# A change to a kernel

A Trainium2 kernel in raw Bass. Each change is traced through the code before it is run; then its result is given, and at the end why.

## The inputs

The reference program's inputs, by name, type and shape:

~~~text
x: float32 [12500, 64]
src: int32 [412500]
dst: int32 [412500]
edge_weight1: float32 [412500, 1]
L0_gnn_W1: float32 [64, 64]
L0_gnn_b1: float32 [64]
L0_gnn_W2: float32 [64, 64]
L0_gnn_b2: float32 [64]
L1_gnn_eW1: float32 [129, 128]
L1_gnn_eb1: float32 [128]
L1_gnn_eW2: float32 [128, 128]
L1_gnn_eb2: float32 [128]
L1_gnn_nW1: float32 [192, 128]
L1_gnn_nb1: float32 [128]
L1_gnn_nW2: float32 [128, 64]
L1_gnn_nb2: float32 [64]
~~~

## The kernel

This version passes the check below. Parts that the changes do not touch are left out, as marked.

~~~python
import concourse.bass as bass
from concourse import mybir
from contextlib import ExitStack
N_NODES = 12500
N_EDGES = 412500
P = 128
NB = 100
ROWS = NB * P
TI = 3224
LAST = N_EDGES - 127 * TI
PAD = 98 * P
EP = TI * P
ND = 99
NBK = 98
F = 64
HID = 128
NCH = 49
# ... lines 18 to 23 stand in the diff
PIECE = 7
NPC = 7
NSLOT = 4
PW = PIECE * 512
BLK = 98
W3 = 3 * F + 1
UNITS = [list(range(NU * g // NGR, NU * (g + 1) // NGR)) for g in range(NGR)]
EPI = 12
MOST = 16.5
def gnn_kernel(nc, x, src, dst, ew, W1, b1, W2, b2, eW1, eb1, eW2, eb2, nW1, nb1, nW2, nb2, out):
# ... lines 34 to 42 left out
    with root:
        def sem(name):
            return root.enter_context(nc.semaphore(name))
        s_mark = sem("s_mark")
# ... lines 47 to 49 left out
        def past(e, s, v):
            if not isinstance(v, int) or v > 0:
                e.wait_ge(s, v)
        def sbt(ctx, name, shape, dt):
            return ctx.enter_context(nc.sbuf_tensor(name, shape, dt))
# ... lines 55 to 78 left out
        iota = sbt(root, "iota", [P, P], fp32)
        iof1 = sbt(root, "iof1", [P, P], fp32)
        idb = sbt(root, "idb", [P, P], bf16)
        iot1 = sbt(root, "iot1", [P, 256], bf16)
# ... lines 83 to 93 left out
        s_w = sem("s_w")
        sm = {n: sbt(root, f"ln_{n}", [P, NB], fp32) for n in ("m", "v")}
        class Norm:
            def __init__(self, name):
                self.steps, self.root, self.n = sem(f"n_{name}"), sem(f"r_{name}"), 0
            def vector(self, e, X, sq, to=None):
                to = Hn if to is None else to
                def link(ins):
                    self.n += 1
                    ins.then_inc(self.steps, 1)
                    e.wait_ge(self.steps, self.n)
# ... lines 105 to 113 left out
            def scalar(self, e):
                e.wait_ge(self.steps, 5)
                e.activation(sm["m"][:, :], sm["v"][:, :], ACT.Sqrt, bias=eps[:, 0:1], scale=1.0 / F).then_inc(self.root, 1)
        def load_x(e, X, s):
            e.dma_start(X[:, 0:97, :], x[0:97 * P, :].rearrange("(b p) f -> p b f", p=P)).then_inc(s, 16)
            e.dma_start(X[0:N_NODES - 97 * P, 97, :], x[97 * P:N_NODES, :]).then_inc(s, 16)
        def load_edges(e, t, a, s):
            for p, n in ((0, 112), (112, 15)):
                e.dma_start(t[p:p + n, 0:TI], a[p * TI:(p + n) * TI].rearrange("(p t) -> p t", t=TI)).then_inc(s, 16)
            e.dma_start(t[127:128, 0:LAST], a[127 * TI:N_EDGES].rearrange("(a t) -> a t", a=1)).then_inc(s, 16)
# ... lines 124 to 144 left out
        GB = 4
        NG = NB // GB
        def bc(t, n):
            return t[:, :].unsqueeze(1).to_broadcast([P, GB, n])
        class Linear:
            def __init__(self, name):
                self.turned, self.copied, self.made, self.out = (sem(f"{name}_{k}") for k in ("t", "tc", "m", "o"))
# ... lines 152 to 172 left out
            def scalar(self, e, call):
                b = call * NG
                for g in range(NG):
# ... lines 176 to 178 left out
                    e.activation(self.hT[g % 2][:, :, :].rearrange("p j n -> p (j n)"), self.pt[g % 2][0:F, :], ACT.Copy).then_inc(self.copied, 1)
            def vector(self, e, call, n, finish):
                b = call * NG
                for g in range(NG):
                    e.wait_ge(self.made, b + g + 1)
                    finish(e, g, self.po[g % 2][:, 0:GB * n].rearrange("p (j n) -> p j n", n=n)).then_inc(self.out, 1)
# ... lines 185 to 197 left out
                    def _(e):
                        lin.scalar(e, call)
                    @block.vector
                    def _(e):
                        lin.vector(e, call, w.shape[1], finish)
# ... lines 203 to 234 stand in the diff
                    load_edges(e, E["d"], dst, s_ld)
                    with nc.allow_non_contiguous_dma(reason="127 elements"):
                        e.dma_start(E["d"][0:127, TI:TI + 1], dst[TI:].rearrange("(a n) -> a n", a=1)[0:1, 0:126 * TI + 1:TI].rearrange("a n -> n a")).then_inc(s_ld, 16)
                    load_edges(e, E["s"], src, s_ld)
# ... lines 239 to 245 stand in the diff
                @block.vector
                def _(e):
                    e.memset(E["d"][:, :], PAD).then_inc(s_c, 1)
# ... lines 249 to 258 stand in the diff
                        nonlocal n
# ... lines 260 to 290 stand in the diff
                           allow_small_or_imprecise_dtypes=True).then_inc(s_fill, 1)
                    e.memset(ones[:, :], 1.0)
                    e.memset(onef[:, :], 1.0)
                    e.iota(iot1[:, :], pattern=[[1, 256]], base=1, channel_multiplier=0, allow_small_or_imprecise_dtypes=True)
                    e.memset(idn[:, :], 0.0).then_inc(s_fill, 1)
                    e.wait_ge(s_fill, 2)
                    e.affine_select(out=idn[:, :], in_=idn[:, :], compare_op=ALU.not_equal, fill=1.0, base=0,
                                    pattern=[[-1, P]], channel_multiplier=1).then_inc(s_fill, 1)
                    e.wait_ge(s_fill, 3)
                    e.tensor_copy(idb[:, :], idn[:, :])
                    e.iota(pio[:, :], pattern=[[P, 2]], base=1, channel_multiplier=1, allow_small_or_imprecise_dtypes=True)
# ... lines 302 to 308 stand in the diff
                        def link(ins):
                            kn[0] += 1
                            ins.then_inc(s_k, 1)
                            e.wait_ge(s_k, kn[0])
                        e.wait_ge(s_km, 1)
                        link(e.tensor_copy(cum[:, :], pk[:, 0:NCH + 1]))
                        link(e.scalar_tensor_tensor(lo[:, :], cum[:, :], -1.0, cum[:, 0:1].to_broadcast([P, NCH + 1]), ALU.mult, ALU.add))
                        link(e.tensor_tensor(gap[:, 0:NCH], lo[:, 1:NCH + 1], lo[:, 0:NCH], ALU.subtract))
# ... lines 317 to 322 left out
                    def _(e):
                        e.matmul(pk[:, 0:NCH + 1], lhsT=onef[:, :], rhs=cum[:, :], start=True, stop=True)
                        e.matmul(pk[:, 256:257], lhsT=onef[:, :], rhs=bad[:, :], start=True, stop=True).then_inc(s_km, 1)
# ... lines 326 to 332 left out
        with tz:
            T3af = sbt(tz, "T3a", [P, BLK * W3], bf16)
            T3a = T3af[:, :].rearrange("p (b f) -> p b f", f=W3)
            lx = ExitStack()
            with lx:
                X = sbt(lx, "X0", [P, NB, F], fp32)
                l_x, l_s = sem("l_x"), sem("l_s")
                norm = Norm("a")
# ... lines 341 to 351 stand in the diff
                        ns = [1]
                        def link(ins):
                            ns[0] += 1
                            ins.then_inc(l_s, 1)
                            e.wait_ge(l_s, ns[0])
                        split3(link, e, T3a, Hn[:, 0:BLK, :], X[:, 0:BLK, :])
# ... lines 358 to 360 left out
            p1 = ExitStack()
            with p1:
                RB = [sbt(p1, f"RB{n}", [P, 2, PIECE, 512], fp8) for n in range(NSLOT)]
                gs = sbt(p1, "rows_of", [P, NU], fp32)
# ... lines 365 to 370 stand in the diff
                dli = sbt(p1, "dli", [P, P], i32)
                sdf = sbt(p1, "sdf", [P, 2, P], fp32)
                sdr = sbt(p1, "sdr", [P, 2, P], bf16)
                wf = sbt(p1, "wf", [P, P], fp32)
                wr = sbt(p1, "wr", [P, P], fp32)
                w3 = sbt(p1, "w3", [P, 3, P], bf16)
                OU = [sbt(p1, f"OU{n}", [P, 2, 3 * P], bf16) for n in range(5)]
                ld = sbt(p1, "ld", [P, 3, TC], fp32)
                pl = sbt(p1, "pl", [P, 2, TC], fp32)
                kd = sbt(p1, "kd", [P, TC], fp32)
                ddc = sbt(p1, "ddc", [P, 1], fp32)
                rk = sbt(p1, "rk", [P, TC], fp32)
# ... lines 383 to 391 left out
                TD = sbt(p1, "TD", [P, 2 * W3], bf16)
                raw = sbt(p1, "raw", [P, 2, W3], fp32)
                et = sbt(p1, "et", [P, 2, F], fp32)
                eq = sbt(p1, "eq", [P, 2], fp32)
                E3 = sbt(p1, "E3", [P, 2, W3], bf16)
                R = [pst(p1, f"R1{n}") for n in range(2)]
                S = pst(p1, "S1")
                HP = pst(p1, "HP1")
                PS = [pst(p1, f"PS{n}", n=1024) for n in range(2)]
# ... lines 401 to 407 stand in the diff
                TR = 260
                d_st = [sem(f"c_dst{n}") for n in range(NSLOT)]
                def uses(n, c):
                    return c * 2 + n // NSLOT if n % NSLOT < 3 else c * 1
                with nc.Block() as block:
# ... lines 413 to 423 left out
                    def _(e):
# ... lines 425 to 444 left out
                        def rows(c):
                            e.wait_ge(a_w, c * NAW + 3)
                            e.dma_start(bk[:, :, DS(c * P, P)], sdr[0:BLK, :, :]).then_inc(d_bk, 16)
                            e.dma_start(dgk[DS(c * 2, 2), :, :, :].rearrange("k q x n -> (k q) x n"), sdr[BLK:KEYS, :, :]).then_inc(d_bk, 16)
                            e.wait_ge(v_f, c * NVF + 8)
                            e.dma_start(wk[:, :, DS(c * P, P)], w3[0:BLK, :, :]).then_inc(d_bk, 16)
                            e.dma_start(dgw[DS(c * 2, 2), :, :, :].rearrange("k q x n -> (k q) x n"), w3[BLK:KEYS, :, :]).then_inc(d_bk, 16)
# ... lines 452 to 460 left out
                        e.wait_ge(d_bk, 64 * NCH)
                    @block.tensor
                    def _(e):
                        def ranks(i, g):
# ... lines 465 to 470 left out
                            e.matmul(b[:, 0:GT * KEYS], lhsT=Ui[:, :], rhs=w.rearrange("p t k -> p (t k)"), start=True, stop=True)
                            if g:
                                e.matmul(b[:, 0:GT * KEYS], lhsT=last[:, :], rhs=cb[(g - 1) % 2][:, :].unsqueeze(1).to_broadcast([P, GT, KEYS]),
                                         start=False, stop=True, skip_group_check=True)
                            for k in range(GT - 1):
                                m = GT - 1 - k
                                ins = e.matmul(b[:, (k + 1) * KEYS:GT * KEYS], lhsT=ones[:, :], rhs=w[:, k:k + 1, :].to_broadcast([P, m, KEYS]),
                                               start=False, stop=True, skip_group_check=True)
                            ins.then_inc(p_r, 1)
# ... lines 480 to 485 stand in the diff
                                ins = e.matmul(S[0:KEYS, 0:2 * P], lhsT=OHf[g % 2][:, k, :], rhs=LH[g % 2][:, k, :],
                                               start=g == 0 and k == 0, stop=g == NGR - 1 and k == GT - 1)
                            ins.then_inc(p_s, 1)
                        def turned(i):
                            e.wait_ge(v_f, i * NVF + 5)
                            e.wait_ge(a_w, i * NAW + 2)
                            e.transpose(S[:, TR:TR + KEYS], sdf[0:KEYS, 0, :], idn[0:KEYS, 0:KEYS])
                            e.transpose(S[:, TR + KEYS:TR + 2 * KEYS], sdf[0:KEYS, 1, :], idn[0:KEYS, 0:KEYS]).then_inc(p_tr, 1)
# ... lines 494 to 511 left out
                        def sums(i, u):
                            if u > 1:
                                wait_here(e, a_u, i * NU + (u + 1))
                            else:
                                e.wait_ge(a_u, i * NU + (u + 1))
                                past(e, a_h, i)
                                e.matmul(HP[:, 0:2 * W3], lhsT=ones[:, :], rhs=zero[:, :], start=True, stop=True)
                            n, k = divmod(u - 1, PIECE)
                            for x_ in range(2):
                                for h in range(2):
                                    at = x_ * 256 + h * P
                                    ins = e.matmul(HP[:, h * W3:(h + 1) * W3], lhsT=RB[n % NSLOT][:, 0, k, at:at + P],
                                                   rhs=T3a[:, 2 * (u - 1) + x_, :], start=False, stop=True, skip_group_check=True)
                            ins.then_inc(p_h, 1)
# ... lines 526 to 541 left out
                        def turn(i, rank, unit, before):
                            for g in range(NGR):
                                us = UNITS[g] if unit else []
# ... lines 545 to 566 left out
                        for u in (47, 48, 49):
                            sums(NCH - 1, u)
                        selves(NCH - 1)
                    @block.scalar
                    def _(e):
                        def count(i, g):
                            v = i * NGR + g
                            e.wait_ge(p_r, v + 1)
                            e.activation(cb[g % 2][:, :], R[g % 2][:, (GT - 1) * KEYS:GT * KEYS], ACT.Copy).then_inc(a_c, 1)
                        def widen(i, g):
# ... lines 577 to 582 stand in the diff
                            e.activation(w3[0:KEYS, 0, :], S[0:KEYS, P:2 * P], ACT.Copy).then_inc(a_w, 1)
                            e.activation(wf[0:KEYS, :], S[0:KEYS, P:2 * P], ACT.Copy).then_inc(a_w, 1)
                            e.wait_ge(v_f, c * NVF + 5)
                            e.activation(sdr[0:KEYS, :, :], sdf[0:KEYS, :, :], ACT.Copy).then_inc(a_w, 1)
                        def keep(i, u):
                            c = i - 1
                            e.wait_ge(p_u, c * NU + (u + 1))
                            if u == 0:
                                past(e, v_dg, c)
                                e.activation(scc[:, :], PS[0][:, 0:2], ACT.Copy).then_inc(a_u, 1)
                                return
                            n, k = divmod(u - 1, PIECE)
                            if u == 1:
                                past(e, v_gs, c * 2)
                            if u == NU // 2:
                                past(e, v_gs, c * 2 + 1)
                            if k == 0:
                                past(e, d_st[n % NSLOT], uses(n, c) * 48)
                                if n >= NSLOT:
                                    e.wait_ge(p_h, c * NU + PIECE * (n - NSLOT + 1))
                                else:
                                    past(e, p_h, c * NU - NU + PIECE * (n + NSLOT + 1 if n < 3 else n + 1))
                            e.sem_inc(s_mark, 1)
                            e.activation(RB[n % NSLOT][:, :, k, :], PS[u % 2][:, :].rearrange("p (a w) -> p a w", a=2), ACT.Copy,
                                         accum_out=gs[:, u:u + 1], saturate=False).then_inc(a_u, 1)
                        def result(c):
                            e.wait_ge(p_h, c * NU + NU)
                            past(e, v_ep, c * EPI)
                            e.activation(raw[:, :, :].rearrange("p h w -> p (h w)"), HP[:, 0:2 * W3], ACT.Copy).then_inc(a_h, 1)
                        def turn(i, rank, unit, before):
                            for g in range(NGR):
                                if unit and g == 0:
                                    record(i - 1)
                                if rank:
                                    widen(i, g)
                                    if g + 1 < NGR:
# ... lines 619 to 629 stand in the diff
                        with e.Fori(2, NCH) as i:
                            turn(i, True, True, True)
                        turn(NCH, False, True, True)
                        result(NCH - 1)
                    @block.vector
                    def _(e):
# ... lines 636 to 640 left out
                        def keys(i):
                            e.wait_ge(d_ld, i * 16 + 16)
                            e.wait_ge(v_key, i * 2 + 2)
                            past(e, v_oh, i * NGR)
                            e.tensor_scalar(kd[:, :], ld[:, 0, :], ddc[:, 0:1], None, ALU.subtract).then_inc(v_key, 1)
                            e.wait_ge(v_key, i * 2 + 3)
# ... lines 647 to 652 stand in the diff
                            past(e, p_s, i * NGR + (g + 1 - NGR))
                            for k in range(GT):
                                ins = e.tensor_scalar(OH[:, g * GT + k, :], iot1[:, 0:KEYS], kd[:, g * GT + k:g * GT + k + 1], None, ALU.is_equal)
                            ins.then_inc(v_oh, 1)
                        def ranks(i, g):
                            e.wait_ge(a_c, i * NGR + (g + 1))
                            past(e, v_rk, i * NGR + g)
                            for k in range(GT):
                                t = g * GT + k
                                ins = e.tensor_tensor_reduce(out=rj[:, k, :], in0=R[g % 2][:, k * KEYS:(k + 1) * KEYS], in1=OH[:, t, :],
                                                             scale=1.0, scalar=0.0, op0=ALU.mult, op1=ALU.add, accum_out=rk[:, t:t + 1])
                            ins.then_inc(v_rk, 1)
# ... lines 665 to 671 stand in the diff
                                                          ALU.is_equal, ALU.mult)
                            ins.then_inc(v_lh, 1)
                        def filled(i):
                            K = KEYS
                            e.wait_ge(p_s, i * NGR + NGR)
                            past(e, v_f, i * NVF)
                            past(e, d_bk, i * 64)
                            past(e, p_tr, i)
                            e.tensor_copy(vi[0:K, :], S[0:K, 0:P]).then_inc(v_f, 1)
                            e.wait_ge(v_f, i * NVF + 1)
                            e.tensor_scalar(sli[0:K, :], vi[0:K, :], 8, None, ALU.arith_shift_right).then_inc(v_f, 1)
                            e.tensor_scalar(dli[0:K, :], vi[0:K, :], 255, None, ALU.bitwise_and).then_inc(v_f, 1)
                            e.wait_ge(v_f, i * NVF + 3)
                            e.tensor_copy(sdf[0:K, 0, :], sli[0:K, :]).then_inc(v_f, 1)
                            e.scalar_tensor_tensor(sdf[0:K, 1, :], sli[0:K, :], 1.0, dli[0:K, :], ALU.min, ALU.add).then_inc(v_f, 1)
                        def sorted_(i):
                            e.wait_ge(p_tr, i + 1)
# ... lines 689 to 692 left out
                            e.tensor_copy(SBall[:, DS(i * KEYS, KEYS)], SBk[:, 0:KEYS]).then_inc(v_sa, 1)
                        def parts(i):
                            e.wait_ge(a_w, i * NAW + 2)
                            e.tensor_tensor(wr[0:KEYS, :], wf[0:KEYS, :], w3[0:KEYS, 0, :], ALU.subtract).then_inc(v_f, 1)
                            e.wait_ge(v_f, i * NVF + 6)
                            e.tensor_copy(w3[0:KEYS, 1, :], wr[0:KEYS, :]).then_inc(v_f, 1)
                            e.wait_ge(v_f, i * NVF + 7)
                            e.tensor_tensor(w3[0:KEYS, 2, :], wr[0:KEYS, :], w3[0:KEYS, 1, :], ALU.subtract).then_inc(v_f, 1)
                        def fullest(i):
                            e.wait_ge(a_c, i * NGR + NGR)
                            e.wait_ge(v_mx, i + 1)
                            e.tensor_tensor(mx[:, :], mx[:, :], cb[(NGR - 1) % 2][:, :], ALU.max).then_inc(v_mx, 1)
                        def unit(i, u):
# ... lines 706 to 772 left out
                        def turn(i, rank, unit_, before):
                            for g in range(NGR):
                                us = UNITS[g] if unit_ else []
# ... lines 776 to 822 left out
                        e.tensor_scalar(eq[:, 0:1], eq[:, 0:1], P + 0.5, None, ALU.is_ge).then_inc(v_key, 1)
                        e.tensor_scalar(eq[:, 1:2], eq[:, 1:2], MOST, None, ALU.is_ge).then_inc(v_key, 1)
                        e.wait_ge(v_key, nm + 4)
                        e.tensor_tensor(flag[:, :], flag[:, :], eq[:, 0:1], ALU.add).then_inc(v_key, 1)
                        e.wait_ge(v_key, nm + 5)
                        e.tensor_tensor(flag[:, :], flag[:, :], eq[:, 1:2], ALU.add).then_inc(v_key, 1)
# ... lines 829 to 843 left out
            with hx:
# ... lines 845 to 854 left out
                h_l = [sem(f"h_l{n}") for n in range(NPC)]
                h_p, h_g, h_d, h_e = (sem(f"h_{n}") for n in "pgde")
# ... lines 857 to 860 left out
                def dense(name, mat, tin, k, count, parts):
                    W = W3 if count else 3 * F
                    tin3 = tin.rearrange("p (b f) -> p b f", f=W3)
                    h_v = sem(f"h_v{name}")
# ... lines 865 to 867 left out
                    with cx:
                        ps = [pst(cx, f"hp{name}{n}") for n in range(2)]
                        with nc.Block() as block:
                            @block.sync
                            def _(e):
                                def turn(i):
                                    for n in range(NPC):
                                        past(e, h_p, i * NPC + (b_p + n + 1 - NPC))
                                        for part, v in mat(i, n):
                                            e.dma_start(RG[part, n, :].bitcast(bf16), v).then_inc(h_l[n], 16)
# ... lines 878 to 958 left out
                with nc.Block() as block:
                    @block.vector
                    def _(e):
                        nf = [6]
                        def link(ins):
                            nf[0] += 1
                            ins.then_inc(l_s, 1)
                            e.wait_ge(l_s, nf[0])
# ... lines 967 to 972 left out
        X = sbt(root, "X", [P, NB, F], fp32)
# ... lines 974 to 977 left out
        s_wb = sem("s_wb")
        with nc.Block() as block:
            @block.sync
            def _(e):
                e.wait_ge(l_s, 13)
                load_x(e, X, l_x)
                e.wait_ge(l_s, 18)
# ... lines 985 to 988 left out
            def _(e):
                e.memset(X[:, :, :], 0.0).then_inc(l_s, 1)
                nw = 13
                def link(ins):
                    nonlocal nw
                    nw += 1
                    ins.then_inc(l_s, 1)
                    e.wait_ge(l_s, nw)
# ... lines 997 to 1002 left out
                e.wait_ge(l_x, 64)
                e.tensor_tensor(X[:, :, :], X[:, :, :], acc64, ALU.add).then_inc(l_s, 1)
                e.wait_ge(l_s, 19)
# ... lines 1006 to 1008 left out
        with gx:
            g_bar, g_ld, g_st, g_v = sem("g_bar"), sem("g_ld"), sem("g_st"), sem("g_v")
            q_i, q_b, q_t, q_e, q_m, q_a = v_oh, v_rk, v_lh, v_un, p_r, p_s
            q_g, q_o, q_w = ([sem(f"g_{n}{m}") for m in range(8)] for n in "gow")
# ... lines 1013 to 1037 left out
            with nc.Block() as block:
# ... lines 1039 to 1148 left out
                def _(e):
                    with e.If(taken(e)):
# ... lines 1151 to 1162 left out
                        def link(ins):
                            nonlocal ng
                            ng += 1
                            ins.then_inc(g_v, 1)
                            e.wait_ge(g_v, ng)
                        for n, (fr, to) in enumerate(HOPS):
                            with e.Fori(0, G8) as j:
                                for m in range(8):
# ... lines 1171 to 1177 left out
                                    e.tensor_scalar(gS[:, :], gT[:, 0:P], gf[:, 0:1], None, ALU.is_equal).then_inc(q_e, 1)
                                    e.wait_ge(q_m, j * 8 + (m + 1))
                                    e.wait_ge(q_o[m], j * 16 + (n * G8 * 16 + 16))
                                    e.tensor_tensor(gA[:, :], gA[:, :], gM[:, 0:F + 1], ALU.add).then_inc(q_a, 1)
# ... lines 1182 to 1197 left out
        NGF = 26
        s_g = [sem(f"s_g{k}") for k in range(16)]
        norm2 = Norm("b")
        tab_n = dram("tab_n", (ROWS, F), fp32)
        QA = 64
        ex = ExitStack()
        Q3b = sbt(ex, "Q3b", [P, (NB - QA) * 3 * HID], bf16)
        Q3 = [v.rearrange("p (b c h) -> p b c h", c=3, h=HID) for v in (ACC[:, 0:QA * 3 * HID // 2].bitcast(bf16), Q3b[:, :])]
        u_0, u_r, u_1, u_2, u_d, u_q = (sem(f"u_{n}") for n in ("0", "r", "1", "2", "d", "q"))
        u_t, u_c, u_m, u_b = lin.turned, lin.copied, lin.made, calls[0] * NG
        tx = ExitStack()
# ... lines 1209 to 1215 stand in the diff
            pP2 = [pst(tx, f"pP2{n}") for n in range(2)]
            pQ2 = [pst(tx, f"pQ2{n}") for n in range(2)]
            def rows_q(g):
                a, b = (Q3[0], g * GB) if g * GB < QA else (Q3[1], g * GB - QA)
                return a[:, b:b + GB, :, :]
            def sums(p, g):
                return p[g % 2][:, :].rearrange("p (j n) -> p j n", n=HID)
            with nc.Block() as block:
                @block.sync
                def _(e):
                    e.wait_ge(norm2.steps, 8)
                    e.dma_start(tab_n.rearrange("(b p) f -> p b f", p=P), H1n[:, :, :]).then_inc(u_q, 16)
# ... lines 1228 to 1234 stand in the diff
                    e.wait_ge(u_q, 16 * NG + 16)
                @block.tensor
                def _(e):
                    e.wait_ge(norm2.steps, 8)
                    for g in range(NG + 1):
                        if g < NG:
                            if g >= 2:
                                e.wait_ge(u_c, u_b + g - 1)
                            for j in range(GB):
                                ins = e.transpose(pt2[g % 2][0:F, j * P:(j + 1) * P], H1n[:, g * GB + j, :], idn[:, :])
                            ins.then_inc(u_t, 1)
                        if g >= 1:
                            q = g - 1
                            e.wait_ge(u_c, u_b + q + 1)
                            if q >= 2:
                                e.wait_ge(u_r, q - 1)
# ... lines 1251 to 1255 left out
                def _(e):
                    norm2.scalar(e)
                    for g in range(NG + 2):
                        if g < NG:
                            e.wait_ge(u_t, u_b + g + 1)
                            if g >= 2:
                                e.wait_ge(u_m, u_b + g - 1)
                            e.activation(hT2[g % 2][:, :, :].rearrange("p j n -> p (j n)"), pt2[g % 2][0:F, :], ACT.Copy).then_inc(u_c, 1)
# ... lines 1264 to 1277 stand in the diff
                    norm2.vector(e, X, acc64, H1n[:, :, :])
                    for g in range(NG + 1):
                        if g < NG:
# ... lines 1281 to 1292 stand in the diff
        l_oh, l_ob, l_w, l_t, l_tc, l_p, l_y, l_2, l_zb, l_z, l_a, l_add = (
            sem(f"l_{n}") for n in ("oh", "ob", "w", "t", "tc", "p", "y", "2", "zb", "z", "a", "add"))
        def skewed(e, slots, ngl, turns):
            depth = max(n for slot in slots for n, _ in slot)
            def turn(i, first, last):
# ... lines 1298 to 1313 left out
        with cx:
# ... lines 1315 to 1335 left out
            l_o, l_sk = sem("l_o"), sem("l_sk")
# ... lines 1337 to 1350 left out
            with nc.Block() as block:
# ... lines 1352 to 1439 left out
                def _(e):
                    with e.If(fits(e)):
                        e.sem_inc(l_y, OFF)
                        e.sem_inc(l_z, OFF)
                        def silu_1(i, g):
                            done(e, l_p, i, g)
                            done(e, l_2, i, g - 2)
                            e.activation(Y[g % 2][:, 0:width(g)], pT[g % 2][:, 0:width(g)], ACT.Silu, bias=nW["eb1s"][:, 0:1]).then_inc(l_y, 1)
# ... lines 1448 to 1455 left out
                def _(e):
                    with e.If(fits(e)):
# ... lines 1458 to 1475 left out
                        def places(i, g):
# ... lines 1477 to 1486 left out
                            e.tensor_tensor(Os[g % 2][:, 0:n, :], sk[q][:, t:t + n].unsqueeze(2).to_broadcast([P, n, P]),
                                            iof1[:, :].unsqueeze(1).to_broadcast([P, n, P]), ALU.is_equal).then_inc(l_ob, 1)
                            yield True
                        def bias2(i, g):
# ... lines 1491 to 1493 left out
                            e.tensor_tensor(Zb[g % 2][:, 0:n * P].rearrange("p (j n) -> p j n", n=HID),
                                            p2[g % 2][:, 0:n * P].rearrange("p (j n) -> p j n", n=HID),
                                            nW["eb2s"][:, :].unsqueeze(1).to_broadcast([P, n, HID]), ALU.add).then_inc(l_zb, 1)
# ... lines 1497 to 1508 left out
        with cx:
            x_bar, x_ld, x_st = sem("x_bar"), sem("x_ld"), sem("x_st")
# ... lines 1511 to 1539 left out
            with nc.Block() as block:
# ... lines 1541 to 1588 left out
                def _(e):
                    with e.If(spills(e)):
# ... lines 1591 to 1593 left out
                        with e.Fori(0, TI // M8) as j:
                            for m in range(M8):
                                e.wait_ge(x_t, j * (2 * M8) + (2 * m + 2))
                                e.activation(xY[:, :], xU[:, 0:P], ACT.Silu, bias=nW["eb1s"][:, 0:1]).then_inc(x_y, 1)
# ... lines 1598 to 1601 left out
                def _(e):
                    with e.If(spills(e)):
# ... lines 1604 to 1610 left out
                        with e.Fori(0, TI // M8) as j:
                            for m in range(M8):
# ... lines 1613 to 1621 left out
                                for n, (a, b) in enumerate(((xQ3[:, 0:HID], xQ3[:, HID:2 * HID]), (xQ[:, :], xQ3[:, 2 * HID:3 * HID]),
                                                            (xQ[:, :], xP[:, 0:HID]), (xQ[:, :], xP[:, HID:2 * HID]), (xQ[:, :], xP[:, 2 * HID:3 * HID]))):
                                    e.tensor_tensor(xQ[:, :], a, b, ALU.add).then_inc(l_add, 1)
                                    e.wait_ge(l_add, s0 + (n + 1))
                                e.scalar_tensor_tensor(xQ[:, :], nW["w1b"][:, :], xW[:, DS(t, 1)], xQ[:, :], ALU.mult, ALU.add).then_inc(x_p, 1)
                                e.wait_ge(x_t, j * (2 * M8) + (2 * m + 2))
                                e.tensor_scalar(xS[:, :], xT[:, 0:P], xf[:, 0:1], None, ALU.is_equal).then_inc(l_add, 1)
                                e.wait_ge(x_2, j * M8 + (m + 1))
                                e.tensor_tensor(xB[:, :], x2[:, 0:HID], nW["eb2s"][:, :], ALU.add).then_inc(x_e, 1)
                                e.wait_ge(l_add, s0 + 6)
                                e.wait_ge(x_m, j * M8 + (m + 1))
                                e.tensor_tensor(xA[:, :], xA[:, :], xM[:, 0:HID], ALU.add).then_inc(x_a, 1)
# ... lines 1634 to 1636 left out
        with fx:
# ... lines 1638 to 1646 left out
            f_l, f_t, f_hc, f_ac, f_u, f_s, f_o, f_v, f_b = (sem(f"f_{n}") for n in ("l", "t", "hc", "ac", "u", "s", "o", "v", "b"))
            f_z = sem("f_z")
            with nc.Block() as block:
                @block.sync
                def _(e):
                    e.dma_start(H1[:, :, :], tab_n.rearrange("(b p) f -> p b f", p=P)).then_inc(f_l, 16)
                    e.dma_start(ACC[:, 0:NBK * HID].rearrange("p (b f) -> p b f", f=HID), agg3[:, 0:NBK, :]).then_inc(f_l, 16)
                    e.wait_ge(f_v, NG)
                    e.dma_start(out[0:97 * P, :].rearrange("(b p) f -> p b f", p=P), OUT[:, 0:97, :]).then_inc(f_l, 16)
                    e.dma_start(out[97 * P:N_NODES, :], OUT[0:N_NODES - 97 * P, 97, :]).then_inc(f_l, 16)
# ... lines 1657 to 1687 left out
                def _(e):
                    for g in range(NG + 1):
                        if g < NG:
# ... lines 1691 to 1693 left out
                            e.activation(hT[g % 2][:, :], ph[0:F, :], ACT.Copy).then_inc(f_hc, 1)
                        if g >= 1:
# ... lines 1696 to 1699 left out
                            e.activation(u[q % 2][:, :], pu[q % 2][:, :], ACT.Silu, bias=nW["nb1s"][:, 0:1]).then_inc(f_s, 1)
                @block.vector
                def _(e):
                    e.memset(ACC[:, NBK * HID:NB * HID], 0.0).then_inc(f_z, 1)
                    for g in range(NG + 2):
# ... lines 1705 to 1709 left out
                        if g >= 2:
# ... lines 1711 to 1713 left out
                            e.tensor_tensor(v, po[q % 2][:, 0:GB * F].rearrange("p (j n) -> p j n", n=F), bc(nW["nb2s"], F),
                                            ALU.add).then_inc(f_b, 1)
                            e.wait_ge(f_b, q + 1)
                            e.tensor_tensor(v, v, X[:, q * GB:(q + 1) * GB, :], ALU.add).then_inc(f_v, 1)
# ... lines 1718 to 1736 left out
~~~

## The check

Each version is built for the chip and then run in the instruction-level simulator with its race detector on. The run must end, and the outputs must be finite and agree with the reference within bounds. A version can fail by a data race, a semaphore race, a deadlock, NaN or inf, wrong values, a read of memory that it has not written, or a refusal by the build. The simulator fills memory that was never written with NaN and refuses most reads of bytes that still belong to an earlier tile. The race detector takes semaphore waits and drains, with what follows from them, as order. Queue order serves between TensorE's matmuls and transposes, except in the row-tile case below; on another engine it does not order a compute instruction's write after an earlier compute instruction's read, whatever the distance. It also counts as data races, when nothing orders them, two engines on one PSUM bank and 32-partition quadrant, reads included; two matmuls from different row tiles of one tiling mode into one bank and quadrant; and two Pool instructions in which different Q7 cores both read or both write the same 16 partitions, the cores being counted from each operand's start partition. A wait on an engine's compute instruction covers its earlier compute instructions. Most reads of SBUF or PSUM bytes last written under another tensor's name are refused, padding included.

## Change 1, to the kernel above

~~~diff
--- before.py
+++ after.py
@@ -18,6 +18,7 @@
 TC = 70
 CAP = TC * P
 GT = 5
+AT = 2
 NGR = TC // GT
 KEYS = 102
 NU = 50
@@ -203,32 +204,28 @@
         def add_bias(name):
             return lambda e, g, p: e.tensor_tensor(acc64[:, g * GB:(g + 1) * GB, :], p, bc(nW[name], F), ALU.add)
         s_ld, s_fill, s_c, s_pc = sem("s_ld"), sem("s_fill"), sem("s_c"), sem("s_pc")
-        s_k, s_km, s_ka = sem("s_k"), sem("s_km"), sem("s_ka")
+        s_k, s_km = sem("s_k"), sem("s_km")
         st = ExitStack()
         with st:
             E = {"s": sbt(st, "E_s", [P, TI], i32), "d": sbt(st, "E_d", [P, TI + 1], i32)}
             Wt = sbt(st, "Wt", [P, TI], fp32)
-            HI = {k: sbt(st, f"HI_{k}", [P, TI], bf16) for k in "sd"}
+            HI = sbt(st, "HI", [P, TI], bf16)
             kk, vv = (ACC[:, n * TI:(n + 1) * TI] for n in range(2))
             itmp, ta = (ACC[:, n * TI:(n + 1) * TI].bitcast(i32) for n in (2, 3))
             tb_ = sbt(st, "tb_", [P, TI], fp32)
             junkb = sbt(st, "junkb", [P, TI], bf16)
             junka = sbt(st, "junka", [P, TI], bf16)
             cum = sbt(st, "cum", [P, NCH + 1], fp32)
-            bias = sbt(st, "bias", [P, NCH + 1], fp32)
+            part = sbt(st, "part", [P, NCH + 1], fp32)
+            edge = sbt(st, "edge", [P, 3], fp32)
+            csum = sbt(st, "csum", [P, 1], fp32)
             lo = sbt(st, "lo", [P, NCH + 1], fp32)
             gap = sbt(st, "gap", [P, NCH + 1], fp32)
             bad = sbt(st, "bad", [P, 1], fp32)
-            HALF_C = NCH // 2
             with nc.Block() as block:
                 @block.scalar
                 def _(e):
                     load_weights(e)
-                    e.wait_ge(s_ka, 1)
-                    e.wait_ge(s_k, 1)
-                    for b in range(1, HALF_C + 1):
-                        e.activation(junka[:, :], HI["d"][:, :], ACT.Sign, bias=bias[:, b:b + 1], accum_out=cum[:, b:b + 1]).then_inc(s_ka, 1)
-                        e.wait_ge(s_ka, b + 1)
                 @block.sync
                 def _(e):
                     e.wait_ge(s_c, 3)
@@ -239,7 +236,7 @@
                     load_edges(e, Wt, ew, s_ld)
                     e.wait_ge(s_ld, 160)
                     e.dma_start(pay[2:3, :].rearrange("a (p t) -> (a p) t", p=P), Wt[:, :]).then_inc(s_pc, 16)
-                    e.wait_ge(s_c, 16)
+                    e.wait_ge(s_c, 15)
                     for n, t in enumerate((kk, vv)):
                         e.dma_start(pay[n:n + 1, :].rearrange("a (p t) -> (a p) t", p=P), t).then_inc(s_pc, 16)
                     e.wait_ge(s_pc, 48)
@@ -249,10 +246,8 @@
                     e.memset(E["s"][:, :], PAD).then_inc(s_c, 1)
                     e.memset(Wt[:, :], 0.0).then_inc(s_c, 1)
                     e.memset(eps[:, :], 1e-5)
-                    e.memset(cum[:, 0:1], float(TI))
                     e.wait_ge(s_fill, 1)
                     e.tensor_scalar(iof1[:, :], iota[:, :], 1.0, None, ALU.add)
-                    e.tensor_scalar(bias[:, :], iota[:, 0:NCH + 1], -2.0, 0.5, ALU.mult, ALU.add).then_inc(s_ka, 1)
                     e.wait_ge(s_ld, 160)
                     n = 3
                     def link(ins):
@@ -260,31 +255,35 @@
                         n += 1
                         ins.then_inc(s_c, 1)
                         e.wait_ge(s_c, n)
-                    link(e.tensor_scalar(itmp, E["d"][:, 0:TI], 7, None, ALU.arith_shift_right))
-                    e.tensor_copy(HI["d"][:, :], itmp).then_inc(s_k, 1)
-                    e.wait_ge(s_k, 1)
                     link(e.tensor_scalar(itmp, E["s"][:, :], 7, None, ALU.arith_shift_right))
-                    link(e.tensor_copy(HI["s"][:, :], itmp))
+                    link(e.tensor_copy(HI[:, :], itmp))
                     link(e.tensor_scalar(itmp, E["s"][:, :], 127, None, ALU.bitwise_and))
                     link(e.tensor_scalar(ta, E["d"][:, 0:TI], 255, None, ALU.bitwise_and))
                     link(e.scalar_tensor_tensor(vv, itmp, 256.0, ta, ALU.mult, ALU.add))
                     link(e.tensor_scalar(vv, vv, 256.0, None, ALU.add))
                     link(e.tensor_scalar(itmp, ta, 6, None, ALU.arith_shift_right))
                     link(e.tensor_tensor(tb_[:, :], E["s"][:, :], E["d"][:, 0:TI], ALU.is_equal))
-                    link(e.scalar_tensor_tensor(kk, itmp, 98.0, HI["s"][:, :], ALU.add, ALU.subtract))
+                    link(e.scalar_tensor_tensor(kk, itmp, 98.0, HI[:, :], ALU.add, ALU.subtract))
                     link(e.tensor_tensor(kk, kk, tb_[:, :], ALU.mult))
-                    link(e.scalar_tensor_tensor(kk, kk, 1.0, HI["s"][:, :], ALU.add, ALU.add))
+                    link(e.scalar_tensor_tensor(kk, kk, 1.0, HI[:, :], ALU.add, ALU.add))
                     e.tensor_scalar(ta, E["d"][:, 0:TI], 8, None, ALU.arith_shift_right).then_inc(s_k, 1)
-                    e.wait_ge(s_k, 2)
+                    e.wait_ge(s_k, 1)
                     e.scalar_tensor_tensor(kk, ta, 128.0, kk, ALU.mult, ALU.add).then_inc(s_c, 1)
                     n += 1
-                    assert n == 16, n
+                    assert n == 15, n
                     link(e.tensor_tensor(itmp, E["d"][:, 1:TI + 1], E["d"][:, 0:TI], ALU.is_lt))
                     link(e.tensor_reduce(bad[:, :], itmp, AX, ALU.max))
-                    for b in range(HALF_C + 1, NCH + 1):
-                        link(e.tensor_scalar(junkb[:, :], HI["d"][:, :], 2.0 * b, 0.0, ALU.is_ge, ALU.add, accum_out=cum[:, b:b + 1]))
-                    e.wait_ge(s_ka, HALF_C + 1)
-                    link(e.tensor_scalar(cum[:, 1:HALF_C + 1], cum[:, 1:HALF_C + 1], 0.5, TI * 0.5, ALU.mult, ALU.add))
+                    link(e.tensor_copy(junkb[:, :], ta))
+                    link(e.tensor_scalar(junka[:, :], junkb[:, :], 1.0, 0.0, ALU.mult, ALU.add, accum_out=csum[:, :]))
+                    link(e.tensor_copy(edge[:, 0:1], junkb[:, 0:1]))
+                    link(e.tensor_tensor(edge[:, 1:2], junkb[:, TI - 1:TI], edge[:, 0:1], ALU.subtract))
+                    link(e.tensor_scalar(edge[:, 1:2], edge[:, 1:2], 1.5, None, ALU.is_ge))
+                    link(e.tensor_tensor(bad[:, :], bad[:, :], edge[:, 1:2], ALU.add))
+                    link(e.scalar_tensor_tensor(csum[:, :], edge[:, 0:1], -float(TI), csum[:, :], ALU.mult, ALU.add))
+                    link(e.tensor_scalar(edge[:, 2:3], edge[:, 0:1], 1.0, None, ALU.add))
+                    link(e.tensor_scalar(cum[:, :], iota[:, 0:NCH + 1], edge[:, 0:1], float(TI), ALU.is_le, ALU.mult))
+                    link(e.tensor_scalar(part[:, :], iota[:, 0:NCH + 1], edge[:, 2:3], csum[:, 0:1], ALU.is_equal, ALU.mult))
+                    link(e.tensor_tensor(cum[:, :], cum[:, :], part[:, :], ALU.add))
                 @block.gpsimd
                 def _(e):
                     e.iota(iota[:, :], pattern=[[1, P]], base=0, channel_multiplier=0,
@@ -302,7 +301,7 @@
             kx = ExitStack()
             with kx:
                 pk = pst(kx, "pk")
-                kn = [2]
+                kn = [1]
                 with nc.Block() as block:
                     @block.vector
                     def _(e):
@@ -341,11 +340,12 @@
                 with nc.Block() as block:
                     @block.sync
                     def _(e):
+                        e.dma_start(X[:, 0:97, :], x[0:97 * P, :].rearrange("(b p) f -> p b f", p=P)).then_inc(l_x, 16)
                         e.wait_ge(l_s, 1)
-                        load_x(e, X, l_x)
+                        e.dma_start(X[0:N_NODES - 97 * P, 97, :], x[97 * P:N_NODES, :]).then_inc(l_x, 16)
                     @block.vector
                     def _(e):
-                        e.memset(X[:, :, :], 0.0).then_inc(l_s, 1)
+                        e.memset(X[:, 97:NB, :], 0.0).then_inc(l_s, 1)
                         e.memset(T3a[:, :, 3 * F:W3], 1.0)
                         e.wait_ge(l_x, 32)
                         norm.vector(e, X, acc64)
@@ -365,6 +365,7 @@
                 mg = sbt(p1, "mg", [P, NU], fp32)
                 OH = sbt(p1, "OH", [P, TC, KEYS], bf16)
                 LH = [sbt(p1, f"LH{n}", [P, GT, 2 * P], fp32) for n in range(2)]
+                LB = [sbt(p1, f"LB{n}", [P, AT, P], bf16) for n in range(2)]
                 OHf = [sbt(p1, f"OHf{n}", [P, GT, KEYS], fp32) for n in range(2)]
                 vi = sbt(p1, "vi", [P, P], i32)
                 sli = sbt(p1, "sli", [P, P], i32)
@@ -401,7 +402,7 @@
                 c_init, v_key, v_oh, v_rk, v_lh, v_sb, v_ld = (sem(f"c_{n}") for n in ("init", "key", "oh", "rk", "lh", "sb", "ld"))
                 v_un, v_dg, v_ep, v_mx, v_gs, p_r, p_s, p_u, p_h = (sem(f"c_{n}") for n in ("un", "dg", "ep", "mx", "gs", "pr", "ps", "pu", "ph"))
                 a_c, a_u, a_h, d_ld = (sem(f"c_{n}") for n in ("ac", "au", "ah", "dld"))
-                a_of, a_w, v_f, p_tr, v_sa, d_bk = (sem(f"c_{n}") for n in ("aof", "aw", "vf", "ptr", "vsa", "dbk"))
+                a_of, a_w, v_f, p_tr, v_sa, d_bk, a_lh, v_lb = (sem(f"c_{n}") for n in ("aof", "aw", "vf", "ptr", "vsa", "dbk", "alh", "vlb"))
                 NVF = 8
                 NAW = 3
                 nm = 2 * NCH + 4
@@ -480,6 +481,7 @@
                         def buckets(i, g):
                             e.wait_ge(v_lh, i * NGR + (g + 1))
                             e.wait_ge(a_of, i * NGR + (g + 1))
+                            e.wait_ge(a_lh, i * NGR + (g + 1))
                             if g == 0:
                                 past(e, v_sb, i)
                             for k in range(GT):
@@ -577,6 +579,14 @@
                             e.wait_ge(v_oh, i * NGR + (g + 1))
                             past(e, p_s, i * NGR + (g - 1))
                             e.activation(OHf[g % 2][:, :, :], OH[:, g * GT:(g + 1) * GT, :], ACT.Copy).then_inc(a_of, 1)
+                        def scaled(i, g):
+                            e.wait_ge(v_lb, i * NGR + (g + 1))
+                            past(e, p_s, i * NGR + (g - 1))
+                            for k in range(AT):
+                                t = g * GT + k
+                                for c in range(2):
+                                    ins = e.activation(LH[g % 2][:, k, c * P:(c + 1) * P], LB[g % 2][:, k, :], ACT.Copy, scale=pl[:, c, t:t + 1])
+                            ins.then_inc(a_lh, 1)
                         def record(c):
                             e.wait_ge(v_f, c * NVF + 1)
                             past(e, d_bk, c * 64)
@@ -619,11 +629,16 @@
                                         count(i, g + 1)
                                     else:
                                         count(i + 1, 0)
-                                if unit:
-                                    for u in UNITS[g]:
-                                        keep(i, u)
-                                        if u == 3 and before:
-                                            result(i - 2)
+                                us = UNITS[g] if unit else []
+                                early = 2 if g == NGR - 1 else len(us)
+                                for u in us[:early]:
+                                    keep(i, u)
+                                    if u == 3 and before:
+                                        result(i - 2)
+                                if rank:
+                                    scaled(i, g)
+                                for u in us[early:]:
+                                    keep(i, u)
                         count(0, 0)
                         turn(0, True, False, False)
                         turn(1, True, True, False)
@@ -647,6 +662,7 @@
                             e.tensor_scalar(ddc[:, :], ddc[:, :], 128.0, None, ALU.add).then_inc(v_key, 1)
                         def payload(i):
                             past(e, v_lh, i * NGR)
+                            past(e, a_lh, i * NGR)
                             e.tensor_copy(pl[:, :, :], ld[:, 1:3, :]).then_inc(v_ld, 1)
                             e.wait_ge(v_ld, i + 1)
                         def onehots(i, g):
@@ -665,7 +681,12 @@
                         def places(i, g):
                             e.wait_ge(v_rk, i * NGR + (g + 1))
                             past(e, p_s, i * NGR + (g - 1))
-                            for k in range(GT):
+                            past(e, a_lh, i * NGR + (g - 1))
+                            for k in range(AT):
+                                t = g * GT + k
+                                ins = e.tensor_scalar(LB[g % 2][:, k, :], iot1[:, 0:P], rk[:, t:t + 1], None, ALU.is_equal)
+                            ins.then_inc(v_lb, 1)
+                            for k in range(AT, GT):
                                 t = g * GT + k
                                 for c in range(2):
                                     ins = e.tensor_scalar(LH[g % 2][:, k, c * P:(c + 1) * P], iot1[:, 0:P], rk[:, t:t + 1], pl[:, c, t:t + 1],
@@ -1209,7 +1230,7 @@
         with tx:
             H1n = sbt(tx, "H1n", [P, NB, F], fp32)
             hT2 = [sbt(tx, f"hT2{n}", [F, GB, P], fp32) for n in range(2)]
-            Pst = [sbt(tx, f"Pst{n}", [P, GB, 3, HID], bf16) for n in range(2)]
+            Pst = [sbt(tx, f"Pst{n}", [P, GB, 3, HID], bf16) for n in range(3)]
             rP = [sbt(tx, f"rP{n}", [P, GB, HID], fp32) for n in range(2)]
             rQ = [sbt(tx, f"rQ{n}", [P, GB, HID], fp32) for n in range(2)]
             pt2 = [pst(tx, f"pt2{n}") for n in range(2)]
@@ -1228,7 +1249,7 @@
                     for g in range(NG):
                         e.wait_ge(u_2, g + 1)
                         e.dma_start(tab_p.rearrange("(b p) f -> p b f", p=P)[:, g * GB:(g + 1) * GB, :],
-                                    Pst[g % 2][:, :, :, :].rearrange("p j c h -> p j (c h)")).then_inc(u_d, 16)
+                                    Pst[g % 3][:, :, :, :].rearrange("p j c h -> p j (c h)")).then_inc(u_d, 16)
                         e.dma_start(tab_q3.rearrange("(b p) f -> p b f", p=P)[:, g * GB:(g + 1) * GB, :],
                                     rows_q(g).rearrange("p j c h -> p j (c h)")).then_inc(u_q, 16)
                     e.wait_ge(u_d, 16 * NG)
@@ -1264,14 +1285,14 @@
                         if g >= 1 and g <= NG:
                             q = g - 1
                             e.wait_ge(u_m, u_b + q + 1)
-                            if q >= 2:
-                                e.wait_ge(u_d, 16 * (q - 1))
-                            e.activation(Pst[q % 2][:, :, 0, :], sums(pP2, q), ACT.Copy)
+                            if q >= 3:
+                                e.wait_ge(u_d, 16 * (q - 2))
+                            e.activation(Pst[q % 3][:, :, 0, :], sums(pP2, q), ACT.Copy)
                             e.activation(rows_q(q)[:, :, 0, :], sums(pQ2, q), ACT.Copy).then_inc(u_0, 1)
                         if g >= 2:
                             q = g - 2
                             e.wait_ge(u_r, q + 1)
-                            e.activation(Pst[q % 2][:, :, 1, :], rP[q % 2][:, :, :], ACT.Copy)
+                            e.activation(Pst[q % 3][:, :, 1, :], rP[q % 2][:, :, :], ACT.Copy)
                             e.activation(rows_q(q)[:, :, 1, :], rQ[q % 2][:, :, :], ACT.Copy).then_inc(u_1, 1)
                 @block.vector
                 def _(e):
@@ -1281,12 +1302,12 @@
                             e.wait_ge(u_0, g + 1)
                             if g >= 2:
                                 e.wait_ge(u_2, g - 1)
-                            e.tensor_tensor(rP[g % 2][:, :, :], sums(pP2, g), Pst[g % 2][:, :, 0, :], ALU.subtract)
+                            e.tensor_tensor(rP[g % 2][:, :, :], sums(pP2, g), Pst[g % 3][:, :, 0, :], ALU.subtract)
                             e.tensor_tensor(rQ[g % 2][:, :, :], sums(pQ2, g), rows_q(g)[:, :, 0, :], ALU.subtract).then_inc(u_r, 1)
                         if g >= 1:
                             q = g - 1
                             e.wait_ge(u_1, q + 1)
-                            e.tensor_tensor(Pst[q % 2][:, :, 2, :], rP[q % 2][:, :, :], Pst[q % 2][:, :, 1, :], ALU.subtract)
+                            e.tensor_tensor(Pst[q % 3][:, :, 2, :], rP[q % 2][:, :, :], Pst[q % 3][:, :, 1, :], ALU.subtract)
                             e.tensor_tensor(rows_q(q)[:, :, 2, :], rQ[q % 2][:, :, :], rows_q(q)[:, :, 1, :], ALU.subtract).then_inc(u_2, 1)
         l_rec = [sem(f"l_rec{h}") for h in range(4)]
         l_pl = [sem(f"l_pl{n}") for n in range(2)]
~~~

### Trace

1. The hunks, in order.
   - `AT = 2` is added.
   - `s_ka` goes. `HI` becomes one bf16 tile. `bias` is replaced by `part`, `edge` and `csum`. The ScalarE Sign loop goes.
   - The sync wait on `s_c` drops from 16 to 15. The VectorE chain computes `cum` from the first and last chunk of each partition.
   - `kn` starts at 1 instead of 2.
   - X0: the DMA of blocks 0 to 96 is issued without waiting, and the memset covers blocks 97 to 99.
   - New `LB`, `a_lh`, `v_lb`. `buckets` waits on `a_lh`, and `scaled` is added on ScalarE. The ScalarE `turn` is split by `early`. `payload` and `places` gain waits.
   - `Pst` goes from two slots to three, with the `u_d` wait moved from `16 * (q - 1)` to `16 * (q - 2)`.

2. Does the `s_c` count hold? The three memsets give 3. The links are itmp, HI, itmp, ta, vv, vv, itmp, tb_, kk, kk, kk, which is 11, so n = 14. The last `kk` makes 15, and `assert n == 15` holds. The sync wait of 15 therefore covers `kk` and `vv`. `s_k` receives one increment, from `ta`, so `kn = [1]` makes the next link wait for 2. Hidden lines that might use a literal `s_k` value are not shown.

3. Is the new `cum` the same number? The old entry b counted elements with `dst >> 7 >= 2b`, that is `dst >> 8 >= b`. With first chunk f and last chunk at most f + 1, the new entry is TI for b <= f, `sum - TI*f` for b = f + 1, and 0 above.
   - Last partition: LAST = 412500 - 409448 = 3052, so 172 pads of 12544 sit in chunk 49. Real nodes end at 12499, chunk 48. Taking f = 48 there, the difference is 1, under 1.5, and entry 49 is 172, as before.
   - The sum is at most 3224*49 = 157976, exact in fp32. The bf16 chunk numbers up to 49 are exact too.
   - A wider partition adds 1 to `bad`, which joins the existing flag. The printed lines show nothing wrong there.

4. Are the new tiles written before they are read? `junkb` is written from `ta` under a link. `junka` is only an output. `csum` comes from the accumulator. `edge` column 0 precedes columns 1 and 2, and each step is linked. `iota` is covered by `s_fill` 1. `ta` is in slice 3 of ACC while the DMAs read slices 0 and 1, so nothing overlaps.

5. Does the early X0 load collide with the memset? The DMA writes blocks 0 to 96 and the memset writes 97 to 99. The second DMA, 84 partitions of block 97, waits for `l_s` 1. VectorE waits for `l_x` 32, the full total of both DMAs, so both loads have landed and the memset is ordered through the second. The earlier stores from the reused space were waited for with `s_pc` 48. `l_x` still ends at 32 here, so the later wait of 64 stands. This closes.

6. Can `scaled` race? For (i, g) it waits `v_lb >= i*14+g+1`, so `LB[g % 2]` is ready. That increment also follows the wait on `v_ld`, so `pl` is ready.
   - It waits `p_s >= i*14+g-1`, so buckets g-2 has finished with `LH[g % 2]`.
   - `places` waits `a_lh >= i*14+g-1`, so scaled g-2 has read `LB[g % 2]`. For i = 0, g = 0 and 1 `past` skips the wait, rightly.
   - VectorE writes k = 2 to 4 and ScalarE writes k = 0 and 1, which are disjoint. `buckets` waits for both.
   - `payload(i)` waits `v_lh >= i*14` and `a_lh >= i*14`, so all readers of the old `pl` are done.
   - The Copy of 0 or 1 times an fp32 pointer scale is legal: the Trainium skill's ScalarE page says scale may be a [128,1] operand, and the product is exact.

7. Can the added waits make a cycle? For g = 13 the units are 46 to 49. ScalarE keeps 46 and 47, then runs `scaled`, then keeps 48 and 49. `count(i+1, 0)` comes before `scaled(i, 13)` and needs ranks (i+1, 0), whose one-hots need only `p_s >= i*14+1`, that is buckets (i, 0). The TensorE and VectorE turn bodies that fix the rest are hidden. No printed line closes a cycle.

8. `Pst`: are the slot indices consistent? Writers of parts 0, 1 and 2, the VectorE readers and the DMA all use modulo 3, with q or g the same group. Slot reuse by group q needs DMA q-3 finished. The line is `if q >= 3: e.wait_ge(u_d, 16 * (q - 2))`.

9. Which increments can meet that wait? All DMAs from `Pst` increment the one semaphore `u_d`, and sync's own wait before each is `e.wait_ge(u_2, g + 1)` only, with no wait of its own on an earlier `u_d` value.
   - Take q = 3, ScalarE iteration g = 4, wait `u_d >= 16`. In iteration g = 3 ScalarE ran part 1 of group 1 and raised `u_1` to 2. VectorE may then write part 2 of group 1 and raise `u_2` to 2. Sync may issue DMA 1 while DMA 0 is still in flight.
   - So 16 can come from a mixture of the engine increments of DMA 0 and DMA 1, while DMA 0 still reads `Pst[0]`. ScalarE then overwrites `Pst[0]`, part 0.
   - Middle trip, q = 12: the wait is 160, the wanted DMA is 9, and DMA 10 may also be issued, with up to 176 possible. Last, q = 24: the wait is 352, DMA 21 is wanted and DMA 22 may be running.
   The Trainium skill's DMA page states that two DMAs in flight sharing one semaphore can satisfy a wait before the earlier has landed, and that completion is not FIFO per issuing engine.

10. Did the older form have the same ambiguity? There group q waited `16 * (q - 1)`. At that moment ScalarE had not yet run part 1 of q-1, so `u_2` was at most q-1 and only DMAs 0 to q-2 could have been issued. The largest possible `u_d` was exactly 16*(q-1), and the wait needed every increment. The third slot loosened the wait by one DMA, and that removed the exactness. Does another wait order DMA q-3 before DMA q-2? `u_q` is waited on only at the end, at 16*NG+16, and the final `u_d` wait is also a total. Nothing orders them.

11. Weighing: the chunk arithmetic, the X0 load and the `LB` hand-off close on the printed lines. The hidden turn bodies leave a small deadlock doubt. The `u_d` wait admits increments from two unordered DMAs at every q from 3 to 24, on the program's structure alone, so the race detector should object to the semaphore. A data race on `Pst` is its consequence and ranks second. Forecast: a semaphore race on `u_d`.

Verdict before the run: it fails with a semaphore race (chance of passing: 9 in 100).

### Result

The version failed with a semaphore race.

~~~text
SemaphoreRace: Activation (I-14058) waits for semaphore $219 u_d >= 16, which can be met by SP (I-13574) (incremented it to 16) and also by SP (I-13577) (incremented it to 32): on hardware the wait may pass after either.
~~~

## Trying a fix

Step 9 found this: wait `u_d >= 16` is q = 3 wanting DMA 0; SP's I-13574 and I-13577 match DMAs 0 and 1. A repair must order each `Pst` store after its predecessor's increments. Sync can do this on `u_d`, keeping three slots without new semaphores.

~~~diff
--- before.py
+++ after.py
@@ -1249,4 +1249,5 @@
                     for g in range(NG):
                         e.wait_ge(u_2, g + 1)
+                        past(e, u_d, 16 * g)
                         e.dma_start(tab_p.rearrange("(b p) f -> p b f", p=P)[:, g * GB:(g + 1) * GB, :],
                                     Pst[g % 3][:, :, :, :].rearrange("p j c h -> p j (c h)")).then_inc(u_d, 16)
~~~

Before store g, sync waits for `16 * g`, the exact total of stores 0 to g - 1. Store q - 2 is thus ordered after the increments that ScalarE's `16 * (q - 2)` counts. Store g - 1 has already been issued, so the new wait closes no cycle; `past` skips zero, and the last total stays 400. No semaphore or SBUF is added. The remaining risk is a later fault hidden by this stop. Chance of passing: 90 in 100.

The patched version passed the check.

The run confirms the cause and that sync's wait closes no cycle; the patched version was not run on a chip. The fault is cured with more order than needed: adjacent `tab_p` stores no longer overlap, and each `tab_q3` store also waits behind `u_d`. The third slot still serves. "A repair must order each `Pst` store after its predecessor's increments" is too strong: separate semaphores for adjacent stores would also do.

## Why change 1 failed

The Trainium skill's DMA page gives the deciding rule: two DMAs in flight on one semaphore can meet a wait before the first is done. With two slots, `16 * (q - 1)` equalled everything that could have been issued, and that protected these lines. A chip would be exposed too, since ScalarE could overwrite `Pst[0]` while DMA 0 still reads it and `tab_p` could get wrong rows (not run).

The trace in hindsight. Steps 9 and 10 decided it. Their counts recompute: 160 against a possible 176 for q = 12, 352 for q = 24, and at most 16*(q-1) in the two-slot form.

Step 1 has a false phrase: the chain does not compute `cum` from the last chunk. `cum` comes from the first chunk in `edge[:, 0:1]` and from the sum of the chunk numbers in `csum`; the last chunk feeds only the test that goes into `bad`.

Step 7 has a false phrase: the one-hots "need only `p_s >= i*14+1`". They also read `kd`, which `keys` writes after waiting for `d_ld`, `v_key` and `v_oh`.

Steps 6 and 7 lean on left-out turn bodies, the first for `payload` coming before `places`. The patched version passes with those hunks unchanged, which settles the deadlock doubt and the chunk arithmetic for this check only. The data race on `Pst` that step 11 ranks second is absent from the patched version: DMA q-2 is issued only after DMA q-3 has landed, so the reuse wait shows that the slot is free.

To carry over. When a ring of buffers drained by DMAs gets one more slot and its reuse wait is loosened by one, count how many DMAs on that semaphore can be issued when the wait runs. If the threshold is below that total and nothing orders the later DMAs after the counted increments, one shared semaphore no longer shows which DMA has finished.
